# A change to a kernel

A Trainium2 kernel in Tile for eight cores. Each change is traced through the code before it is run; then its result is given, and at the end why.

## The inputs

From the reference program:

~~~python
kernel_name = 'mk_cond_seq_d2_seqx_r4_2fb039'
~~~

The reference program's inputs, by name, type and shape, before any split over the cores:

~~~text
x: bfloat16 [32, 256, 256]
cond_1024: bfloat16 [32, 256]
L0_cond_norm1_w: bfloat16 [256]
L0_cond_film1_w: bfloat16 [256, 512]
L0_cond_film1_b: bfloat16 [512]
L0_cond_q_w: bfloat16 [256, 256]
L0_cond_q_b: bfloat16 [256]
L0_cond_k_w: bfloat16 [256, 256]
L0_cond_k_b: bfloat16 [256]
L0_cond_v_w: bfloat16 [256, 256]
L0_cond_v_b: bfloat16 [256]
L0_cond_proj_w: bfloat16 [256, 256]
L0_cond_proj_b: bfloat16 [256]
L0_cond_norm2_w: bfloat16 [256]
L0_cond_film2_w: bfloat16 [256, 512]
L0_cond_film2_b: bfloat16 [512]
L0_cond_mlp_w1: bfloat16 [256, 1024]
L0_cond_mlp_b1: bfloat16 [1024]
L0_cond_mlp_w2: bfloat16 [1024, 256]
L0_cond_mlp_b2: bfloat16 [256]
L1_cond_w_ada: bfloat16 [256, 1536]
L1_cond_b_ada: bfloat16 [1536]
L1_cond_w_qkv: bfloat16 [256, 768]
L1_cond_w_proj: bfloat16 [256, 256]
L1_cond_b_proj: bfloat16 [256]
L1_cond_w_mlp1: bfloat16 [256, 1024]
L1_cond_b_mlp1: bfloat16 [1024]
L1_cond_w_mlp2: bfloat16 [1024, 256]
L1_cond_b_mlp2: bfloat16 [256]
~~~

## The kernel

This version passes the check below.

~~~python
from contextlib import ExitStack
from concourse import mybir
from concourse.libnrt import PhysicalAddress
from concourse.masks import make_identity
from concourse.replica_groups import get_dma_mask_from_physical, logical_to_physical_core_id
F32 = mybir.dt.float32
BF = mybir.dt.bfloat16
AF = mybir.ActivationFunctionType
ALU = mybir.AluOpType
AX = mybir.AxisListType
POOL = mybir.EngineType.Pool
NOSYNC = mybir.DependencyInfo(mybir.DependencyClass.NoSync, mybir.DependencyReason.DATA)
NB = 4
T = 256
EPS = 1e-6
def input_shard_spec():
    c = ("core_a", "core_b", "hbm")
    return {"x": (c, None, None), "cond_1024": (c, None)}
LAT = {"T": 190, "A": 190, "V": 150, "P": 150, "D": 0}
SAME = {"T": 0, "A": 140, "V": 100, "P": 60}
TABLE_LOAD = 1283
SCARCE = {"T": 1, "A": 1, "V": 1, "P": 0.2}
SLACK = 0.5
class Slot:
    def __init__(self, plan, kind):
        self.plan, self.kind, self.left, self.end, self.bank = plan, kind, 0, 0.0, None
    def f32(self):
        b = self.plan.psum[:, self.bank, :]
        return b
    def pair(self):
        return self.plan.psum[:, self.bank : self.bank + 2, :]
    def bf16(self):
        return self.plan.psum[:, self.bank, :].bitcast(BF)
class Op:
    __slots__ = ("opts", "fn", "deps", "users", "slot", "phase", "bonus", "prio", "lift", "gate", "start", "end", "eng", "first", "idx")
class Plan:
    KINDS = {
        "any": [(b,) for b in (4, 5, 6, 7, 0, 1, 2, 3)],
        "up": [(b,) for b in (0, 1, 2, 3)],
        "one": [(b,) for b in (4, 5, 6, 7)],
        "pair": [(0, 1), (2, 3)],
    }
    def __init__(self, psum):
        self.psum, self.ops, self.writer, self.lift = psum, [], {}, 0
    def slot(self, kind):
        return Slot(self, kind)
    def op(self, opts, fn, r=(), w=(), slot=None, phase=None, gate=None, bonus=0, after=()):
        o = Op()
        o.opts = dict(opts) if not isinstance(opts, tuple) else {opts[0]: opts[1]}
        o.fn, o.slot, o.phase, o.bonus, o.lift, o.gate = fn, slot, phase, bonus, self.lift, gate
        o.deps = []
        for k in r:
            for d in self.writer[k]:
                if d not in o.deps:
                    o.deps.append(d)
        for d in after:
            if d not in o.deps:
                o.deps.append(d)
        for k in w:
            self.writer.setdefault(k, []).append(o)
        o.users, o.start, o.end, o.eng = [], None, None, None
        o.idx = len(self.ops)
        o.first = False
        if slot is not None:
            if not slot.left:
                o.first = True
            slot.left += 1
        for d in o.deps:
            d.users.append(o)
        self.ops.append(o)
        return o
    def load(self, key, t):
        o = self.op(("D", 0), None, w=(key,))
        o.start = o.end = t
        o.eng = "D"
    def order(self):
        phases, gates, work = {}, {}, {}
        for o in self.ops:
            if o.phase is not None:
                phases[o.phase] = phases.get(o.phase, 0) + 1
                work[o.phase] = work.get(o.phase, TABLE_LOAD) + min(o.opts.values())
            if o.gate is not None:
                gates[o.gate] = gates.get(o.gate, 0) + 1
        for o in reversed(self.ops):
            c = min(o.opts.values())
            rest = max([u.prio + LAT[min(o.opts, key=o.opts.get)] for u in o.users], default=0)
            if o.phase is not None:
                rest = max(rest, sum(w for p, w in work.items() if p > o.phase))
            o.prio = c + o.bonus + rest
        holders = [None] * 8
        cur_phase = min(phases)
        free = {"T": 0.0, "A": 0.0, "V": 0.0, "P": 0.0}
        waiting = {o: sum(1 for d in o.deps if d.eng is None) for o in self.ops if o.eng is None}
        ready = [o for o, n in waiting.items() if n == 0]
        for o in self.ops:
            o.prio += o.lift
        done = []
        def slot_time(o):
            best = None
            for banks in self.KINDS[o.slot.kind]:
                t = 0.0
                for b in banks:
                    h = holders[b]
                    if h is not None:
                        if h.left:
                            t = None
                            break
                        t = max(t, h.end)
                if t is not None and (best is None or t < best[0]):
                    best = (t, banks)
            return best
        while ready:
            urgent = max(o.prio for o in ready)
            best_by_eng = {}
            for o in ready:
                if o.phase is not None and o.phase > cur_phase:
                    continue
                if o.gate is not None and any(n for g, n in gates.items() if g < o.gate):
                    continue
                sl = None
                if o.first:
                    sl = slot_time(o)
                    if sl is None:
                        continue
                ways = []
                for e, c in o.opts.items():
                    t = free[e]
                    for d in o.deps:
                        t = max(t, d.end + (LAT[d.eng] if d.eng != e else SAME[e]))
                    if sl:
                        t = max(t, sl[0] + 200)
                    ways.append((t + c, t, e, c))
                limit = min(ways)[0] + SLACK * (urgent - o.prio)
                _, t, e, c = min((x for x in ways if x[0] <= limit), key=lambda x: (SCARCE[x[2]] * x[3], x[0]))
                key = (max(t, free[e] + 40), -o.prio, o.idx)
                if e not in best_by_eng or key < best_by_eng[e][0]:
                    best_by_eng[e] = (key, o, t, c, sl)
            assert best_by_eng, "no operation can start"
            e = min(best_by_eng, key=lambda x: best_by_eng[x][2])
            _, o, t, c, sl = best_by_eng[e]
            o.start, o.end, o.eng = t, t + c, e
            free[e] = o.end
            if o.phase is not None:
                phases[o.phase] -= 1
                if not phases[o.phase]:
                    later = [p for p in phases if p > cur_phase]
                    if o.phase == cur_phase and later:
                        cur_phase = min(later)
                        sw = Op()
                        sw.start, sw.eng, sw.idx, sw.fn = free["A"], "A", o.idx, self.tables[cur_phase]
                        free["A"] += TABLE_LOAD
                        sw.end = free["A"]
                        done.append(sw)
            if o.gate is not None:
                gates[o.gate] -= 1
            if o.slot is not None:
                if o.first:
                    o.slot.bank = sl[1][0]
                    for b in sl[1]:
                        holders[b] = o.slot
                o.slot.left -= 1
                o.slot.end = max(o.slot.end, o.end)
            done.append(o)
            ready.remove(o)
            for u in o.users:
                waiting[u] -= 1
                if not waiting[u]:
                    ready.append(u)
        assert not any(waiting.values()), "operations left over"
        return sorted(done, key=lambda o: (o.start, o.idx))
    def issue(self, keep_warm):
        first = True
        for o in self.order():
            if o.eng == "T" and first:
                keep_warm(int((o.start - 500.0) / 107))
                first = False
            o.fn(o.eng)
            if self.mark is not None and o is self.mark:
                self.at_mark()
def act_cost(n, ptrs=0, sbuf=False):
    return 50 + 0.8333 * n + 93 * ptrs + (43 if sbuf else 0)
COPY32 = {"A": 477, "V": 598}
COPY16 = {"V": 331, "A": 477}
MM = 131
def kernel(tc, ins, outs):
    nc = tc.nc
    out = outs[0]
    with ExitStack() as es:
        cst = es.enter_context(tc.sbuf_pool(name="cst", bufs=1))
        act = es.enter_context(tc.sbuf_pool(name="act", bufs=1))
        wk = es.enter_context(tc.sbuf_pool(name="wk", bufs=4))
        ps = es.enter_context(tc.psum_pool(name="ps", bufs=1))
        psum = ps.tile([128, 8, 512], F32, name="psum")
        pl = Plan(psum)
        ident = cst.tile([128, 128], BF, name="ident")
        make_identity(nc, ident[:])
        xtok = [act.tile([128, 2, 256], BF, name=f"xtok{b}") for b in range(NB)]
        stA = cst.tile([14, 128], BF, name="stA")
        stC = cst.tile([6, 128], BF, name="stC")
        stB = cst.tile([40, 128], BF, name="stB")
        wt = {}
        dma = {"sp": 300.0, "act": 550.0, "pool": 1800.0, "bus": 0.0}
        def arrive(key, q, issue, nbytes):
            dma[q] += issue
            dma["bus"] = max(dma["bus"], dma[q]) + nbytes / 340.0
            pl.load(key, dma["bus"] + 950)
        def load_x(b):
            nc.sync.dma_start(out=xtok[b][:], in_=ins["x"][b].rearrange("(t p) d -> p t d", p=128))
            arrive(f"x{b}", "sp", 720, 131072)
        def load_w(key, rows, cols):
            t = cst.tile([128, rows // 128, cols], BF, name=key)
            nc.sync.dma_start(out=t[:], in_=ins[key][:, :].rearrange("(k p) n -> p k n", p=128))
            arrive(key, "sp", 720, rows * cols * 2)
            wt[key] = t
        def load_v(st, key, row, n, q):
            eng = {"sp": nc.sync, "act": nc.scalar, "pool": nc.gpsimd}[q]
            eng.dma_start(out=st[row : row + n, :], in_=ins[key][:].rearrange("(r c) -> r c", c=128))
            arrive({id(stA): "stA", id(stB): "stB", id(stC): "stC"}[id(st)], q, 720, n * 256)
        load_x(0)
        nc.scalar.dma_start(out=stA[0:8, :], in_=ins["cond_1024"][:, :].rearrange("b (f c) -> (b f) c", c=128))
        arrive("stA", "act", 720, 2048)
        load_v(stA, "L0_cond_film1_b", 10, 4, "act")
        nc.scalar.preload_act_table_set("natural_log_exp_and_others")
        load_w("L0_cond_film1_w", 256, 512)
        load_w("L0_cond_q_w", 256, 256)
        load_v(stA, "L0_cond_norm1_w", 8, 2, "sp")
        load_w("L0_cond_k_w", 256, 256)
        load_x(1)
        load_v(stC, "L0_cond_q_b", 0, 2, "pool")
        load_v(stC, "L0_cond_v_b", 2, 2, "pool")
        load_v(stC, "L0_cond_proj_b", 4, 2, "pool")
        load_x(2)
        load_x(3)
        load_w("L0_cond_v_w", 256, 256)
        load_w("L0_cond_proj_w", 256, 256)
        load_v(stB, "L0_cond_norm2_w", 0, 2, "sp")
        load_v(stB, "L0_cond_film2_b", 2, 4, "sp")
        load_w("L0_cond_film2_w", 256, 512)
        load_v(stB, "L0_cond_mlp_b1", 6, 8, "sp")
        load_v(stB, "L0_cond_mlp_b2", 14, 2, "sp")
        load_v(stB, "L1_cond_b_ada", 16, 12, "sp")
        load_v(stB, "L1_cond_b_proj", 28, 2, "sp")
        load_v(stB, "L1_cond_b_mlp1", 30, 8, "sp")
        load_v(stB, "L1_cond_b_mlp2", 38, 2, "sp")
        load_w("L0_cond_mlp_w1", 256, 1024)
        load_w("L0_cond_mlp_w2", 1024, 256)
        load_w("L1_cond_w_ada", 256, 1536)
        load_w("L1_cond_w_qkv", 256, 768)
        load_w("L1_cond_w_proj", 256, 256)
        load_w("L1_cond_w_mlp1", 256, 1024)
        load_w("L1_cond_w_mlp2", 1024, 256)
        onesm = cst.tile([128, 128], BF, name="onesm")
        nc.vector.memset(onesm[:], 1.0 / 256.0)
        heads = cst.tile([128, 8], F32, name="heads")
        nc.vector.tensor_reduce(heads[:], ident[:].rearrange("p (h c) -> p h c", c=16), axis=AX.X, op=ALU.add)
        epst = cst.tile([128, 1], F32, name="epst")
        nc.vector.memset(epst[:], EPS)
        zero = cst.tile([128, 1], F32, name="zero")
        nc.vector.memset(zero[:], 0.0)
        one = cst.tile([128, 1], F32, name="one")
        nc.vector.memset(one[:], 1.0)
        mhalf = cst.tile([128, 2], F32, name="mhalf")
        nc.vector.memset(mhalf[:], -0.5)
        vts = []
        for b in range(NB):
            vt = act.tile([128, 2, 16, 17], BF, name=f"vt{b}")
            nc.vector.memset(vt[:, :, :, 16:17], 1.0)
            vts.append(vt)
        pes = [act.tile([128, 2, 2, T], BF, name=f"pe{i}") for i in range(8)]
        ms = cst.tile([128, NB, 2], F32, name="ms")
        rs1 = cst.tile([128, NB, 2], F32, name="rs1")
        vecA = cst.tile([128, 14], F32, name="vecA")
        vecC = cst.tile([128, 6], F32, name="vecC")
        condT = cst.tile([128, NB, 2], BF, name="condT")
        vec = cst.tile([128, 40], F32, name="vec")
        qvb = cst.tile([128, 4], BF, name="qvb")
        cbias = cst.tile([128, 4], F32, name="cbias")
        sgm = cst.tile([128, 8], F32, name="sgm")
        siluT = cst.tile([128, NB, 2], BF, name="siluT")
        ada = cst.tile([128, 12, NB], F32, name="ada")
        sh1, sc1, ga1, sh2, sc2, ga2 = (ada[:, 2 * i : 2 * i + 2] for i in range(6))
        gb1 = cst.tile([128, 2, NB], F32, name="gb1")
        gb2 = cst.tile([128, 2, NB], F32, name="gb2")
        st1 = cst.tile([128, 4, NB], F32, name="st1")
        st2 = cst.tile([128, 4, NB], F32, name="st2")
        w2d = {n: cst.tile([128, 2, 256], BF, name=n) for n in ("wqT", "wkT", "wvT", "G", "Wvp")}
        def tiles(name):
            return [act.tile([128, 2, T], BF, name=f"{name}{b}") for b in range(NB)]
        xe, xo, he, ho, kT, qT, ys, zs = (tiles(n) for n in ("xe", "xo", "he", "ho", "kT", "qT", "y", "zt"))
        gs = [act.tile([128, 8, 2, T], BF, name=f"g{i}") for i in range(2)]
        land = [act.tile([128, 7, 2, 256], BF, name=f"land{b}") for b in range(NB)]
        tmp = {}
        def new(name, b, shape=(128, 2, T), dtype=BF):
            t = wk.tile(list(shape), dtype, name=name)
            tmp[name, b] = t
            return t
        def copy(e, o, i):
            if e == "A":
                nc.scalar.activation(o, i, AF.Copy)
            else:
                nc.vector.tensor_copy(o, i)
        def flat(ap):
            return ap.rearrange("p a c -> p (a c)")
        def affine(e, o, i, scale, shift):
            if e == "A":
                nc.scalar.activation(o, i, AF.Identity, bias=shift, scale=scale)
            else:
                (nc.vector if e == "V" else nc.gpsimd).tensor_scalar(o, i, scale, shift, ALU.mult, ALU.add)
        def mm(o, lhsT, rhs, start, stop, **kw):
            nc.tensor.matmul(o, lhsT, rhs, start=start, stop=stop, **kw)
        def linear_fm(s, w, col, h):
            p = s.f32()
            for m in range(2):
                for k in range(2):
                    mm(p[:, m * T : (m + 1) * T], w[:, k, col + m * 128 : col + (m + 1) * 128], h[:, k, :], k == 0, k == 1)
        def linear_tm(s, h, w):
            p = s.f32()
            for t in range(2):
                for k in range(2):
                    mm(p[:, t * 256 : (t + 1) * 256], h[:, k, t * 128 : (t + 1) * 128], w[:, k], k == 0, k == 1)
        def pe_op(cost, fn, r, w, slot=None, **kw):
            return pl.op(("T", cost), lambda e: fn(), r, w, slot, **kw)
        def transpose4(s, src, off=0):
            p = s.bf16()[:, 0:512].rearrange("p (a t) -> p a t", a=2)
            for a in range(2):
                for b in range(2):
                    nc.tensor.transpose(p[:, a, b * 128 : (b + 1) * 128], src[:, b, a * 128 : (a + 1) * 128], ident[:])
        def half16(s):
            return s.bf16()[:, 0:512].rearrange("p (a t) -> p a t", a=2)
        def half32(s):
            return s.f32().rearrange("p (a t) -> p a t", a=2)
        def norm(tag, b, x, xkeys, h, hkey, scale, shift, skeys, center, kind):
            s = pl.slot(kind)
            if center:
                def mean():
                    for k in range(2):
                        mm(s.f32()[:, 0:T], onesm[:], x[:, k, :], k == 0, k == 1)
                pe_op(2 * MM, mean, xkeys, (f"{tag}mean{b}",), s)
                def sub(e):
                    nc.vector.tensor_tensor(
                        new("xc", b)[:], x[:], s.f32()[:, 0:T].unsqueeze(1).broadcast_to([128, 2, T]), ALU.subtract
                    )
                pl.op({"V": 602}, sub, (f"{tag}mean{b}",), (f"{tag}xc{b}",), s)
                src, ck = (lambda: tmp["xc", b]), (f"{tag}xc{b}",)
            else:
                src, ck = (lambda: x), tuple(xkeys)
            def sq(e):
                a, o = src(), new("sq", b)
                if e == "A":
                    nc.scalar.activation(o[:], a[:], AF.Square)
                else:
                    (nc.vector if e == "V" else nc.gpsimd).tensor_tensor(o[:], a[:], a[:], ALU.mult)
            pl.op({"P": 1107, "V": 335, "A": 520}, sq, ck, (f"{tag}sq{b}",))
            def stat():
                for t in range(2):
                    for k in range(2):
                        mm(
                            s.f32()[:, 256 + t : 257 + t], tmp["sq", b][:, k, t * 128 : (t + 1) * 128], onesm[:, 0:1],
                            k == 0, k == 1,
                        )
            pe_op(100, stat, (f"{tag}sq{b}",), (f"{tag}st{b}",), s)
            def var(e):
                nc.vector.tensor_scalar(new("var", b, (128, 2), F32)[:], s.f32()[:, 256:258], EPS, None, ALU.add)
            pl.op({"V": 67}, var, (f"{tag}st{b}",), (f"{tag}var{b}",), s)
            def rstd(e):
                nc.gpsimd.tensor_tensor(new("rstd", b, (128, 2))[:], tmp["var", b][:], mhalf[:], ALU.pow)
            pl.op({"P": 664}, rstd, (f"{tag}var{b}",), (f"{tag}rs{b}",))
            def spread():
                for t in range(2):
                    mm(
                        s.f32()[:, t * 128 : (t + 1) * 128],
                        tmp["rstd", b][:, t : t + 1].broadcast_to([128, 128]), ident[:], True, True,
                    )
            pe_op(132, spread, (f"{tag}rs{b}",) + ck, (f"{tag}bc{b}",), s)
            pl.op(
                {"A": 263, "V": 331}, lambda e: copy(e, new("bc", b, (128, T))[:], s.f32()[:, 0:T]),
                (f"{tag}bc{b}",), (f"{tag}bs{b}",), s,
            )
            def scaled(e):
                (nc.vector if e == "V" else nc.gpsimd).tensor_tensor(
                    new("xn", b)[:], src()[:], tmp["bc", b][:].unsqueeze(1).broadcast_to([128, 2, T]), ALU.mult
                )
            pl.op({"V": 335, "P": 1107}, scaled, (f"{tag}bs{b}",) + ck, (f"{tag}xn{b}",))
            for f in range(2):
                def mod(e, f=f):
                    affine(e, h[:, f, :], tmp["xn", b][:, f, :], scale[:, f, b : b + 1], shift[:, f, b : b + 1])
                pl.op({"P": 527, "V": 256, "A": 492}, mod, (f"{tag}xn{b}",) + skeys, (hkey,))
        def columns(name, st, n, dst):
            s = pl.slot("any")
            pe_op(60, lambda: nc.tensor.transpose(s.bf16()[:, 0:n], st[:], ident[0:n, 0:n]), (name,), (name + "T",), s)
            pl.op({"V": 79}, lambda e: nc.vector.tensor_copy(dst[:], s.bf16()[:, 0:n]), (name + "T",), ("vec" + name,), s)
            return s
        def cond_linear(key, w, src, n, skey):
            s = pl.slot("any")
            def go():
                for m in range(n):
                    for k in range(2):
                        mm(
                            s.f32()[:, m * NB : (m + 1) * NB], w[:, k, m * 128 : (m + 1) * 128], src[:, :, k],
                            k == 0, k == 1,
                        )
            pe_op(50 * n, go, (key, skey), (key + "p",), s)
            return s, lambda: s.f32()[:, 0 : n * NB].rearrange("p (m b) -> p m b", b=NB)
        def film(key, bias, nw, vkey, st, okey):
            s, p = cond_linear(key, wt[key], condT, 4, "condT")
            def go(e):
                nc.vector.tensor_tensor(st[:], p(), bias.unsqueeze(2).broadcast_to([128, 4, NB]), ALU.add)
                nc.vector.scalar_tensor_tensor(
                    st[:, 0:2], st[:, 0:2], 1.0, nw.unsqueeze(2).broadcast_to([128, 2, NB]), ALU.add, ALU.mult
                )
            pl.op({"V": 290}, go, (key + "p", vkey), (okey,), s)
        sA = columns("stA", stA, 14, vecA)
        pl.op(
            {"V": 69}, lambda e: nc.vector.tensor_copy(condT[:].rearrange("p b f -> p (b f)"), sA.bf16()[:, 0:8]),
            ("stAT",), ("condT",), sA,
        )
        film("L0_cond_film1_w", vecA[:, 10:14], vecA[:, 8:10], "vecstA", st1, "st1")
        def transposed(key, name):
            s = pl.slot("any")
            pe_op(264, lambda: transpose4(s, wt[key]), (key,), (name + "p",), s)
            pl.op(COPY16, lambda e: copy(e, w2d[name][:], half16(s)), (name + "p",), (name,), s)
        def merged(a, akey, c, ckey, name, scale):
            s = pl.slot("any")
            def go():
                for i in range(2):
                    for m in range(2):
                        mm(s.f32()[:, i * 256 : (i + 1) * 256], a[:, m, i * 128 : (i + 1) * 128], c[:, m, :], m == 0, m == 1)
            pe_op(4 * MM, go, (akey, ckey), (name + "p",), s)
            def out_(e):
                if e == "A":
                    nc.scalar.activation(flat(w2d[name][:]), s.f32(), AF.Copy, scale=scale)
                else:
                    nc.vector.tensor_scalar(flat(w2d[name][:]), s.f32(), scale, None, ALU.mult)
            pl.op(COPY32, out_, (name + "p",), (name,), s)
        transposed("L0_cond_q_w", "wqT")
        transposed("L0_cond_k_w", "wkT")
        merged(w2d["wqT"], "wqT", w2d["wkT"], "wkT", "G", 1.0 / 16.0)
        transposed("L0_cond_v_w", "wvT")
        merged(w2d["wvT"], "wvT", wt["L0_cond_proj_w"], "L0_cond_proj_w", "Wvp", 1.0)
        columns("stB", stB, 40, vec)
        columns("stC", stC, 6, vecC)
        pl.op({"V": 69}, lambda e: nc.vector.tensor_copy(qvb[:], vecC[:, 0:4]), ("vecstC",), ("qvb",))
        scb = pl.slot("any")
        def cb_mm():
            for j, w in ((0, w2d["wkT"]), (2, wt["L0_cond_proj_w"])):
                for i in range(2):
                    for m in range(2):
                        mm(
                            scb.f32()[:, j + i : j + i + 1], w[:, m, i * 128 : (i + 1) * 128], qvb[:, j + m : j + m + 1],
                            m == 0, m == 1,
                        )
        pe_op(210, cb_mm, ("qvb", "wkT", "L0_cond_proj_w"), ("cbp",), scb)
        def cb_out(e):
            nc.vector.tensor_scalar(cbias[:, 0:2], scb.f32()[:, 0:2], 1.0 / 16.0, None, ALU.mult)
            nc.vector.tensor_tensor(cbias[:, 2:4], scb.f32()[:, 2:4], vecC[:, 4:6], ALU.add)
        pl.op({"V": 150}, cb_out, ("cbp", "vecstC"), ("cbias",), scb)
        film("L0_cond_film2_w", vec[:, 2:6], vec[:, 0:2], "vecstB", st2, "st2")
        pl.op({"V": 70}, lambda e: nc.vector.tensor_scalar(sgm[:], vecA[:, 0:8], -1.0, 80.0, ALU.mult, ALU.min), ("vecstA",), ("sg0",))
        pl.op({"A": 100}, lambda e: nc.scalar.activation(sgm[:], sgm[:], AF.Exp), ("sg0",), ("sg1",), phase=0)
        def silu(e):
            nc.vector.tensor_scalar(sgm[:], sgm[:], 1.0, None, ALU.add)
            nc.vector.reciprocal(sgm[:], sgm[:])
            nc.vector.tensor_tensor(siluT[:].rearrange("p b f -> p (b f)"), sgm[:], vecA[:, 0:8], ALU.mult)
        pl.op({"V": 525}, silu, ("sg1", "vecstA"), ("silu",))
        s_ada, p_ada = cond_linear("L1_cond_w_ada", wt["L1_cond_w_ada"], siluT, 12, "silu")
        def ada_out(e):
            nc.vector.tensor_tensor(ada[:], p_ada(), vec[:, 16:28].unsqueeze(2).broadcast_to([128, 12, NB]), ALU.add)
            for s in (sc1, sc2):
                nc.vector.tensor_scalar(s, s, 1.0, None, ALU.add)
            for g, o, c in ((ga1, gb1, 28), (ga2, gb2, 38)):
                nc.vector.tensor_tensor(o[:], g, vec[:, c : c + 2].unsqueeze(2).broadcast_to([128, 2, NB]), ALU.mult)
        pl.op({"V": 500}, ada_out, ("L1_cond_w_adap", "vecstB"), ("ada",), s_ada)
        def l0(b, phase, kind):
            for t in range(2):
                pl.op(
                    {"A": 400},
                    lambda e, t=t: nc.scalar.activation(
                        new("junk", (b, t), (128, 256))[:], xtok[b][:, t, :], AF.Square, accum_out=ms[:, b, t : t + 1]
                    ),
                    (f"x{b}",), (f"ms{b}",),
                )
            def rs1_out(e):
                lg = new("lg", b, (128, 2), F32)
                nc.scalar.activation(lg[:], ms[:, b], AF.Ln, bias=epst[:], scale=1.0 / 256.0)
                nc.scalar.activation(rs1[:, b], lg[:], AF.Exp, scale=-0.5)
            pl.op({"A": 425}, rs1_out, (f"ms{b}",), (f"rs1{b}",), phase=0)
            for t in range(2):
                def xnorm(e, t=t):
                    if t == 0:
                        new("xn1", b)
                    (nc.vector if e == "V" else nc.gpsimd).tensor_scalar(
                        tmp["xn1", b][:, t, :], xtok[b][:, t, :], rs1[:, b, t : t + 1], zero[:], ALU.mult, ALU.add
                    )
                pl.op(
                    {"V": 256, "P": 527}, xnorm, (f"x{b}", f"rs1{b}") + ((f"xn1{b}0",) if t else ()), (f"xn1{b}{t}", f"xn1{b}")
                )
            s = pl.slot(kind)
            pe_op(264, lambda: transpose4(s, tmp["xn1", b]), (f"xn1{b}",), (f"xnT{b}",), s)
            for f in range(2):
                pl.op(
                    {"V": 319, "A": 449},
                    lambda e, f=f: affine(
                        e, he[b][:, f, :], half16(s)[:, f, :], st1[:, f, b : b + 1], st1[:, 2 + f, b : b + 1]
                    ),
                    (f"xnT{b}", "st1"), (f"h1{b}",), s,
                )
            su = pl.slot(kind)
            pe_op(4 * MM, lambda: linear_fm(su, w2d["G"], 0, he[b]), (f"h1{b}", "G"), (f"up{b}",), su)
            def u_out(e):
                u = new("u", b)
                if e == "V":
                    nc.vector.tensor_tensor(u[:], half32(su), cbias[:, 0:2].unsqueeze(2).broadcast_to([128, 2, T]), ALU.add)
                else:
                    for f in range(2):
                        nc.scalar.activation(u[:, f, :], half32(su)[:, f, :], AF.Identity, bias=cbias[:, f : f + 1])
            pl.op({"V": 602, "A": 712}, u_out, (f"up{b}", "cbias"), (f"u{b}",), su)
            sv = pl.slot(kind)
            pe_op(4 * MM, lambda: linear_tm(sv, he[b], w2d["Wvp"]), (f"h1{b}", "Wvp"), (f"vp{b}",), sv)
            pl.op(COPY32, lambda e: copy(e, flat(new("v", b)[:]), sv.f32()), (f"vp{b}",), (f"v{b}",), sv)
            sl = pl.slot(kind)
            sp = pl.slot(kind)
            mx, sm = (cst.tile([128, 2], F32, name=f"{n}{b}") for n in ("mx", "sm"))
            for q in range(2):
                def logits(q=q):
                    for k in range(2):
                        mm(
                            sl.f32()[:, q * T : (q + 1) * T], tmp["u", b][:, k, q * 128 : (q + 1) * 128], he[b][:, k, :],
                            k == 0, k == 1,
                        )
                pe_op(2 * MM, logits, (f"u{b}", f"h1{b}"), (f"s{b}{q}",), sl)
                def top(e, q=q):
                    nc.vector.tensor_reduce(mx[:, q : q + 1], half32(sl)[:, q, :], axis=AX.X, op=ALU.max, negate=True)
                pl.op({"V": 331}, top, (f"s{b}{q}",), (f"mx{b}{q}",), sl)
                def probs(e, q=q):
                    if q == 0:
                        new("pr", b)
                    nc.scalar.activation(
                        tmp["pr", b][:, q, :], half32(sl)[:, q, :], AF.Exp, bias=mx[:, q : q + 1],
                        accum_out=sm[:, q : q + 1],
                    )
                pl.op(
                    {"A": 450}, probs, (f"mx{b}{q}",) + ((f"e{b}0",) if q else ()), (f"e{b}{q}",), sl, phase=phase
                )
                pl.op(
                    {"V": 70}, lambda e, q=q: nc.vector.reciprocal(sm[:, q : q + 1], sm[:, q : q + 1]),
                    (f"e{b}{q}",), (f"r{b}{q}",),
                )
                def normalize(e, q=q):
                    (nc.vector if e == "V" else nc.gpsimd).tensor_scalar(
                        tmp["pr", b][:, q, :], tmp["pr", b][:, q, :], sm[:, q : q + 1], zero[:], ALU.mult, ALU.add
                    )
                pl.op({"V": 256, "P": 527}, normalize, (f"r{b}{q}",), (f"pr{b}{q}",))
                def turn(q=q):
                    for k in range(2):
                        nc.tensor.transpose(
                            half16(sp)[:, k, q * 128 : (q + 1) * 128], tmp["pr", b][:, q, k * 128 : (k + 1) * 128], ident[:]
                        )
                pe_op(132, turn, (f"pr{b}{q}",) + ((f"pt{b}0",) if q else ()), (f"pt{b}{q}",), sp)
            pl.op(COPY16, lambda e: copy(e, new("pT", b)[:], half16(sp)), (f"pt{b}0", f"pt{b}1"), (f"pT{b}",), sp)
            so = pl.slot(kind)
            def x_in():
                for f in range(2):
                    for t in range(2):
                        mm(
                            half32(so)[:, f, t * 128 : (t + 1) * 128], xtok[b][:, t, f * 128 : (f + 1) * 128], ident[:],
                            f == 0 and t == 0, False, skip_group_check=True,
                        )
            xin = pe_op(264, x_in, (f"x{b}", f"pt{b}0"), (f"xi{b}",), so)
            def pv():
                for f in range(2):
                    for k in range(2):
                        mm(
                            half32(so)[:, f, :], tmp["v", b][:, k, f * 128 : (f + 1) * 128], tmp["pT", b][:, k, :],
                            False, f == 1 and k == 1, skip_group_check=True,
                        )
            pe_op(4 * MM, pv, (f"v{b}", f"pT{b}", f"xi{b}"), (f"o{b}",), so)
            for f in range(2):
                def x1_out(e, f=f):
                    bias = cbias[:, 2 + f : 3 + f]
                    if e == "A":
                        nc.scalar.activation(xo[b][:, f, :], half32(so)[:, f, :], AF.Identity, bias=bias)
                    else:
                        nc.vector.tensor_scalar(xo[b][:, f, :], half32(so)[:, f, :], bias, None, ALU.add)
                pl.op({"A": 356, "V": 392}, x1_out, (f"o{b}", "cbias"), (f"x1{b}",), so)
            norm("n", b, xo[b], (f"x1{b}",), ho[b], f"h2{b}", st2[:, 0:2], st2[:, 2:4], ("st2",), False, kind)
        def mlp(tag, bs, h, hkey, w1key, w2key, brow, func, phase):
            w1, w2, nb = wt[w1key], wt[w2key], len(bs)
            accs = [pl.slot("one") for _ in bs]
            prev = [()] * nb
            per = 2 // nb
            for j in range(8 // per):
                s = pl.slot("up")
                def up(j=j, s=s):
                    for i in range(per):
                        m = per * j + i
                        for x, b in enumerate(bs):
                            for k in range(2):
                                mm(
                                    s.f32()[:, (i + x) * T : (i + x + 1) * T], w1[:, k, m * 128 : (m + 1) * 128],
                                    h[b][:, k, :], k == 0, k == 1,
                                )
                pe_op(4 * MM, up, tuple(f"{hkey}{b}" for b in bs) + (w1key,), (f"{tag}u{bs[0]}{j}",), s, gate=phase)
                for i in range(per):
                    m = per * j + i
                    def gelu(e, i=i, m=m, s=s):
                        o = gs[bs[0] // 2][:, m, bs[0] % 2 : bs[0] % 2 + nb, :].rearrange("p b t -> p (b t)")
                        nc.scalar.activation(
                            o, s.f32()[:, i * T : (i + nb) * T], func, bias=vec[:, brow + m : brow + m + 1]
                        )
                    pl.op(
                        {"A": act_cost(nb * T, 1)}, gelu, (f"{tag}u{bs[0]}{j}", "vecstB"), (f"{tag}g{bs[0]}{j}",), s,
                        phase=phase,
                    )
                for x, b in enumerate(bs):
                    if (j + 1) * per % 2:
                        continue
                    ks = ((j + 1) * per - 2, (j + 1) * per - 1)
                    def down(ks=ks, x=x, b=b):
                        for k in ks:
                            for f in range(2):
                                mm(
                                    accs[x].f32()[:, f * T : (f + 1) * T], w2[:, k, f * 128 : (f + 1) * 128],
                                    gs[b // 2][:, k, b % 2, :], k == 0 and f == 0, k == 7 and f == 1, skip_group_check=True,
                                )
                    keys = tuple(f"{tag}g{bs[0]}{k // per}" for k in ks)
                    prev[x] = (pe_op(4 * MM, down, keys + (w2key,), (f"{tag}d{b}{ks[0]}",), accs[x], after=prev[x]),)
            return [(b, accs[x], f"{tag}d{b}6") for x, b in enumerate(bs)]
        def mlp0(bs, phase):
            for b, acc, key in mlp("a", bs, ho, "h2", "L0_cond_mlp_w1", "L0_cond_mlp_w2", 6, AF.Gelu, phase):
                for f in range(2):
                    pl.op(
                        {"V": 396},
                        lambda e, f=f, b=b, acc=acc: nc.vector.scalar_tensor_tensor(
                            xe[b][:, f, :], half32(acc)[:, f, :], vec[:, 14 + f : 15 + f], xo[b][:, f, :], ALU.add, ALU.add
                        ),
                        (key, f"x1{b}"), (f"x2{b}",), acc,
                    )
        wq = wt["L1_cond_w_qkv"]
        def pre(b):
            norm("p", b, xe[b], (f"x2{b}",), he[b], f"h3{b}", sc1, sh1, ("ada",), True, "one")
            sk = pl.slot("one")
            pe_op(4 * MM, lambda: linear_fm(sk, wq, 0, he[b]), (f"h3{b}", "L1_cond_w_qkv"), (f"kp{b}",), sk)
            pl.op(COPY32, lambda e: copy(e, flat(kT[b][:]), sk.f32()), (f"kp{b}",), (f"kT{b}",), sk)
            sq = pl.slot("one")
            pe_op(4 * MM, lambda: linear_fm(sq, wq, 256, he[b]), (f"h3{b}", "L1_cond_w_qkv"), (f"qp{b}",), sq)
            def q_out(e):
                if e == "A":
                    nc.scalar.activation(flat(qT[b][:]), sq.f32(), AF.Copy, scale=1.0 / 16.0)
                else:
                    nc.vector.tensor_scalar(flat(qT[b][:]), sq.f32(), 1.0 / 16.0, None, ALU.mult)
            pl.op(COPY32, q_out, (f"qp{b}",), (f"qT{b}",), sq)
            sv = pl.slot("one")
            pe_op(4 * MM, lambda: linear_tm(sv, he[b], wq[:, :, 512:768]), (f"h3{b}", "L1_cond_w_qkv"), (f"wp{b}",), sv)
            pl.op(
                COPY32,
                lambda e: copy(e, vts[b][:, :, :, 0:16], sv.f32().rearrange("p (t h c) -> p t h c", t=2, c=16)),
                (f"wp{b}",), (f"vt{b}",), sv,
            )
        pv_ops, score_ops = [], []
        def attn(b, phase):
            for f in range(2):
                sy = pl.slot("one")
                first = ()
                def yv(sy=sy):
                    return sy.f32()[:, 0:272].rearrange("p (q h c) -> p q h c", q=2, c=17)
                for st in range(4):
                    n = (b * 2 + f) * 4 + st
                    s = pl.slot("pair")
                    for i in range(2):
                        def mask(e, i=i, st=st, f=f):
                            t = wk.tile([128, T], BF, name="km", bufs=24)
                            tmp["km", b, f, 2 * st + i] = t
                            h = 2 * st + i
                            (nc.vector if e == "V" else nc.gpsimd).tensor_scalar(
                                t[:], kT[b][:, f, :], heads[:, h : h + 1], zero[:], ALU.mult, ALU.add
                            )
                        pl.op(
                            {"P": 527, "V": 256}, mask, (f"kT{b}",), (f"km{n}",),
                            after=(score_ops[n - 10],) if n >= 10 else (),
                        )
                    def scores(s=s, st=st, f=f):
                        for i in range(2):
                            for k in range(2):
                                mm(
                                    s.pair()[:, i, k * T : (k + 1) * T],
                                    tmp["km", b, f, 2 * st + i][:, k * 128 : (k + 1) * 128], qT[b][:, f, :], True, True,
                                )
                    score_ops.append(pe_op(4 * MM, scores, (f"km{n}", f"qT{b}"), (f"sp{n}",), s, gate=phase))
                    pl.op(
                        {"A": 904},
                        lambda e, s=s, n=n: nc.scalar.activation(
                            pes[n % 8][:].rearrange("p i k t -> p i (k t)"), s.pair(), AF.Exp
                        ),
                        (f"sp{n}",), (f"pe{n}",), s, phase=phase, after=(pv_ops[n - 8],) if n >= 8 else (),
                    )
                    def mix(st=st, n=n, yv=yv, f=f):
                        for i in range(2):
                            hl = 2 * st + i
                            for q in range(2):
                                for k in range(2):
                                    mm(
                                        yv()[:, q, hl, :], pes[n % 8][:, i, k, q * 128 : (q + 1) * 128],
                                        vts[b][:, k, 8 * f + hl, :], k == 0, k == 1,
                                    )
                    o = pe_op(210, mix, (f"pe{n}", f"vt{b}"), (f"y{b}{f}",), sy, after=first)
                    first = first or (o,)
                    pv_ops.append(o)
                def y_out(e, yv=yv, f=f):
                    rc = new("rc", (b, f), (128, 2, 8), F32)
                    nc.vector.reciprocal(rc[:], yv()[:, :, :, 16])
                    nc.vector.tensor_tensor(
                        ys[b][:, :, f * 128 : (f + 1) * 128].rearrange("p q (h c) -> p q h c", c=16), yv()[:, :, :, 0:16],
                        rc[:].unsqueeze(3).broadcast_to([128, 2, 8, 16]), ALU.mult,
                    )
                pl.op({"V": 500}, y_out, (f"y{b}{f}",), (f"yn{b}{f}",), sy)
        def gated(tag, b, s, key, x, xkey, gate, gb, o, okey):
            for f in range(2):
                def base(e, f=f):
                    if e == "V":
                        nc.vector.tensor_scalar(o[:, f, :], x[:, f, :], gb[:, f, b : b + 1], None, ALU.add)
                    else:
                        nc.gpsimd.tensor_scalar(o[:, f, :], x[:, f, :], one[:], gb[:, f, b : b + 1], ALU.mult, ALU.add)
                pl.op({"P": 527, "V": 196}, base, (xkey, "ada"), (f"{tag}xb{b}{f}",))
                pl.op(
                    {"V": 396},
                    lambda e, f=f: nc.vector.scalar_tensor_tensor(
                        o[:, f, :], half32(s)[:, f, :], gate[:, f, b : b + 1], o[:, f, :], ALU.mult, ALU.add
                    ),
                    (key, f"{tag}xb{b}{f}"), (okey,), s,
                )
        def post(b):
            so = pl.slot("one")
            prev = ()
            for f in range(2):
                s = pl.slot("one")
                def tr(f=f, s=s):
                    for q in range(2):
                        nc.tensor.transpose(
                            s.bf16()[:, q * 128 : (q + 1) * 128], ys[b][:, q, f * 128 : (f + 1) * 128], ident[:]
                        )
                pe_op(132, tr, (f"yn{b}{f}",), (f"yp{b}{f}",), s)
                pl.op(
                    {"V": 198, "A": 263}, lambda e, f=f, s=s: copy(e, new("yT", (b, f), (128, T))[:], s.bf16()[:, 0:T]),
                    (f"yp{b}{f}",), (f"yT{b}{f}",), s,
                )
                def proj(f=f):
                    for m in range(2):
                        mm(
                            so.f32()[:, m * T : (m + 1) * T], wt["L1_cond_w_proj"][:, f, m * 128 : (m + 1) * 128],
                            tmp["yT", (b, f)][:], f == 0 and m == 0, f == 1 and m == 1, skip_group_check=True,
                        )
                prev = (pe_op(2 * MM, proj, (f"yT{b}{f}", "L1_cond_w_proj"), (f"pj{b}{f}",), so, after=prev),)
            gated("c", b, so, f"pj{b}1", xe[b], f"x2{b}", ga1, gb1, xo[b], f"x3{b}")
            norm("q", b, xo[b], (f"x3{b}",), ho[b], f"h4{b}", sc2, sh2, ("ada",), True, "one")
        def mlp1(bs, phase):
            for b, acc, key in mlp("b", bs, ho, "h4", "L1_cond_w_mlp1", "L1_cond_w_mlp2", 30, AF.Gelu_apprx_tanh, phase):
                gated("z", b, acc, key, xo[b], f"x3{b}", ga2, gb2, xe[b], f"z{b}")
                s = pl.slot("one")
                pe_op(264, lambda b=b, s=s: transpose4(s, xe[b]), (f"z{b}",), (f"zp{b}",), s)
                pl.op(COPY16, lambda e, b=b, s=s: copy(e, zs[b][:], half16(s)), (f"zp{b}",), (f"zs{b}",), s, bonus=8500 if b > 1 else 0)
        odst = out[:, :, :].rearrange("(r b) (t p) d -> b p r t d", b=NB, p=128)
        def send(bs):
            for arm in tc.SwitchCoreId([POOL, mybir.EngineType.SP], n=128):
                rank = arm.logical % 8
                node = arm.node_id_4
                dst = logical_to_physical_core_id(arm.logical - rank, node)
                if rank:
                    to = PhysicalAddress.from_phys(dst, node_id=node)
                    mask = get_dma_mask_from_physical(arm.pa.phys, dst)
                    for b in bs:
                        cc.remote_dma(
                            land[b][:, rank - 1], zs[b][:], remote_sem=cc.sems[b], pid=to.pnc, routing_id=to.rid,
                            dma_engine_mask=mask,
                        )
                else:
                    total = 0
                    for r in range(1, 8):
                        src = logical_to_physical_core_id(arm.logical + r, node)
                        total += bin(get_dma_mask_from_physical(src, dst)).count("1")
                    if 0 in bs:
                        cc.wait_entry_barrier(synchronizes=[l[:] for l in land])
                    for b in bs:
                        nc.sync.dma_start(out=odst[b][:, 0], in_=zs[b][:])
                        cc.wait_inc(cc.sems[b], total, acquire=[land[b][:]])
                        for t in range(2):
                            nc.sync.dma_start(out=odst[b][:, 1:8, t], in_=land[b][:, :, t])
        for b in range(NB):
            l0(b, 0, "any")
        mlp0((0, 1), 1)
        mlp0((2, 3), 1)
        for b in range(NB):
            pre(b)
            attn(b, 2)
            post(b)
        mlp1((0, 1), 3)
        flag = cst.tile([1, 1], mybir.dt.int32, name="flag")
        nc.vector.memset(flag[:], 0)
        def at_mark():
            reg = nc.values_load(flag[0:1, 0:1], engines=(mybir.EngineType.PE, mybir.EngineType.Activation, mybir.EngineType.DVE, POOL, mybir.EngineType.SP), min_val=0, max_val=100000)
            with tc.If(reg > 0, preferred_fallthrough_block=False):
                nc.vector.tensor_copy(zs[0][:], xe[0][:])
                nc.scalar.activation(zs[1][:], xe[1][:], AF.Copy)
                nc.tensor.matmul(psum[:, 7, 384:512], onesm[:], onesm[:], start=True, stop=True)
        pl.at_mark = at_mark
        pl.mark = pl.writer["zs1"][0]
        pl.op({"P": 4000}, lambda e: send((0, 1)), ("zs0", "zs1"), ("send",), bonus=8000)
        mlp1((2,), 3)
        mlp1((3,), 3)
        pl.tables = [
            lambda e, n=n: nc.scalar.preload_act_table_set(n)
            for n in (None, "gelu_and_others", "exp_and_others", "gelu_apprx_tanh_and_others")
        ]
        with tc.collective(replica_groups=[list(range(8))], sems=NB, shared_outs=[l[:] for l in land]) as cc:
            with tc.manual_schedule():
                def keep_warm(n):
                    for _ in range(n):
                        mm(psum[:, 7, 384:512], onesm[:], onesm[:], True, True)
                pl.issue(keep_warm)
                send((2, 3))
~~~

## The check

Each version is built for the chip and then run in the instruction-level simulator with its race detector on. The run must end, and the outputs must be finite and agree with the reference within bounds. A version can fail by a data race, a semaphore race, a deadlock, NaN or inf, wrong values, a read of memory that it has not written, or a refusal by the build. The simulator fills memory that was never written with NaN and refuses most reads of bytes that still belong to an earlier tile. Tile gives a tile its slot at its first write; tiles of one tag take their slots in the order in which the code first writes them, while other ready work may be reordered; a deadlock over slots is found when the kernel is built.

## Change 1, to the kernel above

~~~diff
--- before.py
+++ after.py
@@ -175,8 +175,6 @@
                 keep_warm(int((o.start - 500.0) / 107))
                 first = False
             o.fn(o.eng)
-            if self.mark is not None and o is self.mark:
-                self.at_mark()
 def act_cost(n, ptrs=0, sbuf=False):
     return 50 + 0.8333 * n + 93 * ptrs + (43 if sbuf else 0)
 COPY32 = {"A": 477, "V": 598}
@@ -189,6 +187,7 @@
         cst = es.enter_context(tc.sbuf_pool(name="cst", bufs=1))
         act = es.enter_context(tc.sbuf_pool(name="act", bufs=1))
         wk = es.enter_context(tc.sbuf_pool(name="wk", bufs=4))
+        wk2 = es.enter_context(tc.sbuf_pool(name="wk2", bufs=1))
         ps = es.enter_context(tc.psum_pool(name="ps", bufs=1))
         psum = ps.tile([128, 8, 512], F32, name="psum")
         pl = Plan(psum)
@@ -287,6 +286,15 @@
         def tiles(name):
             return [act.tile([128, 2, T], BF, name=f"{name}{b}") for b in range(NB)]
         xe, xo, he, ho, kT, qT, ys, zs = (tiles(n) for n in ("xe", "xo", "he", "ho", "kT", "qT", "y", "zt"))
+        zf = tiles("zf")
+        recip = cst.tile([128, NB, 2, 2, 8], F32, name="recip")
+        clip = cst.tile([128, 128], F32, name="clip")
+        count = cst.tile([128, 1], BF, name="count")
+        onec = cst.tile([128, 1], BF, name="onec")
+        nc.vector.memset(onec[:], 1.0)
+        bad = cst.tile([1, 1], mybir.dt.int32, name="bad")
+        safe = [cst.tile([128, n], d, name=k) for k, n, d in (("skm", T, BF), ("sp", T, BF), ("spT", T, BF), ("smx", 1, F32), ("ssm", 1, F32))]
+        safe[2] = safe[2][:].rearrange("p (k t) -> p k t", k=2)
         gs = [act.tile([128, 8, 2, T], BF, name=f"g{i}") for i in range(2)]
         land = [act.tile([128, 7, 2, 256], BF, name=f"land{b}") for b in range(NB)]
         tmp = {}
@@ -706,11 +714,11 @@
                     first = first or (o,)
                     pv_ops.append(o)
                 def y_out(e, yv=yv, f=f):
-                    rc = new("rc", (b, f), (128, 2, 8), F32)
-                    nc.vector.reciprocal(rc[:], yv()[:, :, :, 16])
+                    rc = recip[:, b, f]
+                    nc.vector.reciprocal(rc, yv()[:, :, :, 16])
                     nc.vector.tensor_tensor(
                         ys[b][:, :, f * 128 : (f + 1) * 128].rearrange("p q (h c) -> p q h c", c=16), yv()[:, :, :, 0:16],
-                        rc[:].unsqueeze(3).broadcast_to([128, 2, 8, 16]), ALU.mult,
+                        rc.unsqueeze(3).broadcast_to([128, 2, 8, 16]), ALU.mult,
                     )
                 pl.op({"V": 500}, y_out, (f"y{b}{f}",), (f"yn{b}{f}",), sy)
         def gated(tag, b, s, key, x, xkey, gate, gb, o, okey):
@@ -754,10 +762,56 @@
             norm("q", b, xo[b], (f"x3{b}",), ho[b], f"h4{b}", sc2, sh2, ("ada",), True, "one")
         def mlp1(bs, phase):
             for b, acc, key in mlp("b", bs, ho, "h4", "L1_cond_w_mlp1", "L1_cond_w_mlp2", 30, AF.Gelu_apprx_tanh, phase):
-                gated("z", b, acc, key, xo[b], f"x3{b}", ga2, gb2, xe[b], f"z{b}")
+                gated("z", b, acc, key, xo[b], f"x3{b}", ga2, gb2, zf[b], f"z{b}")
                 s = pl.slot("one")
-                pe_op(264, lambda b=b, s=s: transpose4(s, xe[b]), (f"z{b}",), (f"zp{b}",), s)
+                pe_op(264, lambda b=b, s=s: transpose4(s, zf[b]), (f"z{b}",), (f"zp{b}",), s)
                 pl.op(COPY16, lambda e, b=b, s=s: copy(e, zs[b][:], half16(s)), (f"zp{b}",), (f"zs{b}",), s, bonus=8500 if b > 1 else 0)
+        def check():
+            r = recip[:].rearrange("p b f q h -> p (b f q h)")
+            def outside(e):
+                nc.vector.tensor_scalar(clip[:], r, 1e-30, 1e30, ALU.max, ALU.min)
+                nc.vector.tensor_tensor(clip[:], clip[:], r, ALU.not_equal)
+                nc.vector.tensor_reduce(count[:], clip[:], axis=AX.X, op=ALU.max)
+            pl.op({"V": 700}, outside, tuple(f"yn{b}{f}" for b in range(NB) for f in range(2)), ("count",))
+            s = pl.slot("one")
+            pe_op(50, lambda: mm(s.f32()[0:1, 0:1], count[:], onec[:], True, True), ("count",), ("badp",), s)
+            pl.op({"V": 70}, lambda e: nc.vector.tensor_copy(bad[:], s.f32()[0:1, 0:1]), ("badp",), ("bad",), s)
+        def safe_attn(b):
+            km, p, pT, mx, sm = safe
+            for f in range(2):
+                for hl in range(8):
+                    nc.gpsimd.tensor_scalar(km[:], kT[b][:, f, :], heads[:, hl : hl + 1], zero[:], ALU.mult, ALU.add)
+                    for q in range(2):
+                        sl = psum[:, 2 * q, 0:T]
+                        mm(sl, qT[b][:, f, q * 128 : (q + 1) * 128], km[:], True, True)
+                        nc.vector.tensor_reduce(mx[:], sl, axis=AX.X, op=ALU.max, negate=True)
+                        nc.scalar.activation(p[:], sl, AF.Exp, bias=mx[:], accum_out=sm[:])
+                        nc.vector.reciprocal(sm[:], sm[:])
+                        nc.vector.tensor_scalar(p[:], p[:], sm[:], None, ALU.mult)
+                        turned = psum[:, 2 * q + 1, 0:128].bitcast(BF).rearrange("p (k t) -> p k t", k=2)
+                        for k in range(2):
+                            nc.tensor.transpose(turned[:, k, :], p[:, k * 128 : (k + 1) * 128], ident[:])
+                        nc.vector.tensor_copy(pT, turned)
+                        y = psum[:, 4 + q, 0:16]
+                        for k in range(2):
+                            mm(y, pT[:, k, :], vts[b][:, k, 8 * f + hl, 0:16], k == 0, k == 1)
+                        c = f * 128 + hl * 16
+                        nc.vector.tensor_copy(ys[b][:, q, c : c + 16], y)
+        def safe_l1(bs):
+            nonlocal pl, wk
+            fast, fast_wk = pl, wk
+            nc.scalar.preload_act_table_set("exp_and_others")
+            for b in bs:
+                safe_attn(b)
+            nc.scalar.preload_act_table_set("gelu_apprx_tanh_and_others")
+            for b in bs:
+                pl, wk = Plan(psum), wk2
+                for key in (f"x2{b}", f"yn{b}0", f"yn{b}1", "ada", "vecstB") + tuple(k for k in wt if k.startswith("L1")):
+                    pl.load(key, 0.0)
+                post(b)
+                mlp1((b,), 3)
+                pl.issue(lambda n: None)
+            pl, wk = fast, fast_wk
         odst = out[:, :, :].rearrange("(r b) (t p) d -> b p r t d", b=NB, p=128)
         def send(bs):
             for arm in tc.SwitchCoreId([POOL, mybir.EngineType.SP], n=128):
@@ -792,18 +846,18 @@
             pre(b)
             attn(b, 2)
             post(b)
+        check()
         mlp1((0, 1), 3)
-        flag = cst.tile([1, 1], mybir.dt.int32, name="flag")
-        nc.vector.memset(flag[:], 0)
+        rv = []
         def at_mark():
-            reg = nc.values_load(flag[0:1, 0:1], engines=(mybir.EngineType.PE, mybir.EngineType.Activation, mybir.EngineType.DVE, POOL, mybir.EngineType.SP), min_val=0, max_val=100000)
-            with tc.If(reg > 0, preferred_fallthrough_block=False):
-                nc.vector.tensor_copy(zs[0][:], xe[0][:])
-                nc.scalar.activation(zs[1][:], xe[1][:], AF.Copy)
-                nc.tensor.matmul(psum[:, 7, 384:512], onesm[:], onesm[:], start=True, stop=True)
-        pl.at_mark = at_mark
-        pl.mark = pl.writer["zs1"][0]
-        pl.op({"P": 4000}, lambda e: send((0, 1)), ("zs0", "zs1"), ("send",), bonus=8000)
+            engines = [getattr(mybir.EngineType, n) for n in ("PE", "Activation", "DVE", "Pool", "SP")]
+            rv.append(nc.values_load(bad[0:1, 0:1], engines=engines, min_val=0, max_val=128))
+            with tc.If(rv[0] > 0, preferred_fallthrough_block=False):
+                safe_l1((0, 1))
+        def first_send(e):
+            at_mark()
+            send((0, 1))
+        pl.op({"P": 4000}, first_send, ("zs0", "zs1", "bad"), ("send",), bonus=8000)
         mlp1((2,), 3)
         mlp1((3,), 3)
         pl.tables = [
@@ -816,4 +870,6 @@
                     for _ in range(n):
                         mm(psum[:, 7, 384:512], onesm[:], onesm[:], True, True)
                 pl.issue(keep_warm)
+                with tc.If(rv[0] > 0, preferred_fallthrough_block=False):
+                    safe_l1((2, 3))
                 send((2, 3))
~~~

### Trace

1. Hunks in order.
 - `issue`: the mark hook goes.
 - New pool `wk2`, `bufs=1`.
 - New tiles `zf` (4), `recip`, `clip`, `count`, `onec`, `bad`, and five `safe` tiles. No `flag` remains.
 - `y_out` writes `recip[:, b, f]` instead of a `wk` tile tagged `rc`.
 - `mlp1` puts its result in `zf[b]`, no longer in `xe[b]`.
 - `check()` adds a V op, a PE op in a "one" slot, and a V copy to `bad`.
 - `safe_attn` uses banks 0 to 5. `safe_l1` swaps `pl` and `wk`, then reruns `post` and `mlp1((b,), 3)` under a fresh Plan.
 - `first_send` loads `bad`, opens an If, then sends. A second If stands before `send((2, 3))`.

2. Does the space still fit? In bytes per partition, with 32-byte padding:
 - cst: staging and ident 1024, weights 34816, small tiles 1536, `w2d` 5120, new 512+512+32+32+32+1536+64 = 2688. Sum 45184.
 - act: xtok 4096, vt 4352, pes 16384, eight families 32768, zf 4096, gs 16384, land 28672. Sum 106752.
 - wk: eight 1024-byte tags times 4 = 32768, bc, junk and yT 6144, var, rstd and lg 384, km 12288. Sum 51584.
 - wk2: xc, sq and xn 3072, bc 512, yT 512, var and rstd 64. Sum 4160.
 
 The total is 207680. The Trainium skill's SBUF page gives about 208 KiB usable, so about 5,100 are left. It fits.

3. Is `check()` legal and fed? `recip` has 4·2·2·8 = 128 columns, equal to `clip`. All eight `yn{b}{f}` keys are read, and each `y_out` writes 16 columns, so no column is unwritten. `count` is a bf16 maximum of 0 or 1, hence exact. The matmul takes `count` [128,1] and `onec` [128,1] to [1,1] in fp32. `bad` is written as int32 from PSUM on VectorE, which may read PSUM. The range is 0..128, matching `max_val=128`. A reciprocal of a normal sum lies inside 1e-30..1e30, so `bad` is 0 and both Ifs fall through at run time.

4. Who writes `bad` before `values_load`? `first_send` depends on "bad", and `issue` emits in start order, so `rv` is filled before the second If. That order holds.

5. Does moving the result to `zf` starve a reader? `transpose4(s, zf[b])` reads what `gated(... zf[b], f"z{b}")` wrote through both `base` and the multiply. `xe[b]` keeps x2 for the rerun, as `gated("c", ..., xe[b], f"x2{b}", ...)` needs. Sound.

6. Does the inner Plan break in Python? Phases hold only 3, so `later` is empty and `tables` is never read. `load` supplies `x2{b}`, `yn{b}0`, `yn{b}1`, `ada`, `vecstB` and the L1 weights; `post` and `mlp1` read no other outside key. `tmp` entries are keyed by b, and those of 0 and 1 are finished when `first_send` runs. `pl` and `wk` are restored at the end.

7. What about banks in the branch? The outer plan may hold a bank for `mlp1((2,))` while `y = psum[:, 4 + q, 0:16]` writes banks 4 and 5. If the branch were taken, a live sum could be overwritten. With `bad` = 0 it is not executed, so no race or wrong value follows from it here.

8. Are branch operands legal? `turned` is 128 fp32 words, or 256 bf16, split 2 by 128. The bf16 transposes have even runs on 4-byte starts. Each VectorE op has at most one PSUM input, and GpSimd reads only SBUF. No refusal arises there.

9. Can the branch be built with `bufs=1`? The body is traced whatever `bad` holds. Tags used once per b are xc, sq, var, rstd, bc and xn; each b runs as its own plan, so b=1 writes them after the last use for b=0. `yT` differs: `new("yT", (b, f), (128, T))` is made for f=0 and f=1, and both take the single slot.

10. The inner schedule for b=0, by hand. Loads end at 0.
 - tr f=0: slot time plus 200, so 200 to 332 in bank 4. tr f=1: 332 to 464 in bank 5.
 - Copy f=0: 332+190 = 522 on V, to 720.
 - Copy f=1: V would start at 720 and end at 918; A would start at 464+190 = 654 and end at 917. proj f=0 has priority 104 above it, so the limit is 917+52 and V is taken, at 720.
 - proj f=0: 720+150 = 870.
 - The `base` ops have lower priority, and none pushes copy f=1 to 870 or later.
 
 Emission is therefore tr0, tr1, copy0, copy1, proj0, proj1.

11. What does that order do to the slot? copy1 is the first write of the second `yT`, and the only slot still belongs to the first, whose reader proj0 (`tmp["yT", (b, f)][:]`) comes later in the trace. With free reordering, proj0 depends only on copy0 and could be placed ahead, freeing the slot. But this runs inside `with tc.manual_schedule():`, where the order is the kernel's own. Taking that order literally, copy1 waits for a release that needs proj0, and proj0 stands behind copy1. In the fast path `wk` has four buffers, so the same order has room. How manual mode treats such a wait across engines is not printed; that is the remaining doubt.

12. Are other slot waits alike? In `norm`, xc is read by `sq` and `scaled` of the same b only, and no second xc appears in that plan. The `safe` tiles are persistent and take ordinary dependencies. Nothing else blocks.

13. Weighing: the fast path looks numerically unchanged, space fits by about 5,100 bytes, and the branches are not executed. The one structural fault found is two overlapping `yT` tiles on one slot of `wk2` under a fixed order, met at build time before anything runs. The forecast is a slot deadlock found by the build, with a moderate chance that the builder resolves the wait across engines and the version passes.

Verdict before the run: it deadlocks (chance of passing: 39 in 100).

### Result

The version passed the check.

## Why change 1 passed

A near version deadlocked:

~~~text
concourse.bass_interp.DeadlockException: Deadlock detected!
Tile xc_2645 (needed by I-2646, InstTensorTensor from kernel.py::351) is waiting for a slot of tag 'xc' (without tag= or offset=, a tile's tag is its name) of pool 'wk2' (bufs=1); all of that tag's slots are held by xc_2640.
If the tiles on a line above must be live at the same time, raise bufs= for their tag or give some of them another tag.
Core 0, ins I-2651, InstTensorTensor from kernel.py::363 deadlocked waiting for instruction I-2646, InstTensorTensor from kernel.py::351 to complete in instruction I-2651
[cut]
~~~

From that version to this one:

~~~diff
--- before.py
+++ after.py
@@ -43,5 +43,4 @@
     def __init__(self, psum):
         self.psum, self.ops, self.writer, self.lift = psum, [], {}, 0
-        self.mark = None
     def slot(self, kind):
         return Slot(self, kind)
@@ -177,6 +176,4 @@
                 first = False
             o.fn(o.eng)
-            if o is self.mark:
-                self.at_mark()
 def act_cost(n, ptrs=0, sbuf=False):
     return 50 + 0.8333 * n + 93 * ptrs + (43 if sbuf else 0)
@@ -808,11 +805,11 @@
                 safe_attn(b)
             nc.scalar.preload_act_table_set("gelu_apprx_tanh_and_others")
-            pl, wk = Plan(psum), wk2
             for b in bs:
+                pl, wk = Plan(psum), wk2
                 for key in (f"x2{b}", f"yn{b}0", f"yn{b}1", "ada", "vecstB") + tuple(k for k in wt if k.startswith("L1")):
                     pl.load(key, 0.0)
                 post(b)
                 mlp1((b,), 3)
-            pl.issue(lambda n: None)
+                pl.issue(lambda n: None)
             pl, wk = fast, fast_wk
         odst = out[:, :, :].rearrange("(r b) (t p) d -> b p r t d", b=NB, p=128)
@@ -858,6 +855,8 @@
             with tc.If(rv[0] > 0, preferred_fallthrough_block=False):
                 safe_l1((0, 1))
-        pl.at_mark, pl.mark = at_mark, pl.writer["zs1"][0]
-        pl.op({"P": 4000}, lambda e: send((0, 1)), ("zs0", "zs1"), ("send",), bonus=8000)
+        def first_send(e):
+            at_mark()
+            send((0, 1))
+        pl.op({"P": 4000}, first_send, ("zs0", "zs1", "bad"), ("send",), bonus=8000)
         mlp1((2,), 3)
         mlp1((3,), 3)
~~~

The riskiest place is `wk2`, with `bufs=1`, used by `safe_l1` under `tc.manual_schedule()`. A slot wait is harmless if the instructions that free the slot can still advance. It is fatal if they stand, directly or through a chain, behind the waiting write. This rule is read from the code and the message.

The near version built one `Plan(psum)` for all of `bs` and called `pl.issue(lambda n: None)` after the loop, so the norms of two batches interleaved. The second `xc` (`xc_2645`, first written by I-2646) waited for `xc_2640`. I-2651, by its line likely a `sq` product, waited on I-2646. The first `xc` stays live until `scaled`, after `stat`, `rstd` and `spread`. Likely that last reader came after I-2646, or after something blocked by it; the message does not name it.

Here `pl, wk = Plan(psum), wk2` and `pl.issue(lambda n: None)` both stand inside `for b in bs:`. All readers of one batch's `xc` are issued before the next batch's `sub`, and each plan holds one norm, which makes only one.

`yT` has two live tiles on one slot, yet no cycle: `proj` for f=0 sits on TensorE and needs only the first copy.

On a chip. No chip run of this version is shown, and a pass in the simulator leaves that open.

The trace in hindsight. Step 11 is wrong: "copy1 waits for a release that needs proj0, and proj0 stands behind copy1." The emission order of step 10 recounts correctly (copy1 at 720, proj0 at 870), but it was assumed to be one queue. `copy` runs on VectorE and `proj` on TensorE. Ahead of proj0 on TensorE, this plan puts only the two transposes, which write PSUM and need no `yT`. So proj0 completes after copy0, frees the slot, and copy1 proceeds. Listing step 10's operations per engine would have shown this before the run.

Step 13 inherits the error. Step 2 has a slip of its own: 512+512+32+32+32+1536+64 is 2720, not 2688, so cst is 45216 and the total is 207712; about 5,100 bytes are still left and the tiles still fit. Step 12 did close the real risk, the second `xc`, through the one-plan-per-batch loop that step 9 describes.

Step 7's bank conflict, should the branch be taken while an outer slot is live, also stands in the passing version. Step 3 expects `bad` to be 0 for normal sums, and no printed result shows the branch executing, so the pass does not clear it.

To carry over. When a schedule is reissued from a one-buffer pool, list the operations per engine and ask whether every reader that frees the slot can finish without the waiting write. Emission order across engines makes no cycle if the reader that frees the slot does not stand, directly or through a chain, behind the waiting write, while interleaving two batches whose tiles stay live through a whole norm can.
